# A change to a kernel

A Trainium2 kernel in Tile for eight cores. Each change is traced through the code before it is run; then its result is given, and at the end why.

## The inputs

From the reference program:

~~~python
kernel_name = 'mk_metaformer_d1_conv_nhwc256_r4_46091d'
~~~

The reference program's inputs, by name, type and shape, before any split over the cores:

~~~text
x: bfloat16 [16, 56, 56, 64]
L0_conv_W_qkv: bfloat16 [64, 192]
L0_conv_W_proj: bfloat16 [64, 64]
L0_conv_b_proj: bfloat16 [64]
L0_conv_W_k: bfloat16 [64, 64]
L0_conv_W_gt: bfloat16 [64, 64]
L0_ffn_gate_w: bfloat16 [64, 8]
L0_ffn_gate_b: bfloat16 [8]
L0_ffn_w1: bfloat16 [8, 64, 256]
L0_ffn_b1: bfloat16 [8, 256]
L0_ffn_w2: bfloat16 [8, 256, 64]
L0_ffn_b2: bfloat16 [8, 64]
~~~

## The kernel

This version passes the check below. Parts that the changes do not touch are left out, as marked.

~~~python
import numpy as np
import concourse.bass as bass
import concourse.tile as tile
from concourse import mybir
from concourse.kernels.custom_comms.mesh import tile_mesh_allgather_device
DT = mybir.dt
F32, BF16, F16, U32 = DT.float32, DT.bfloat16, DT.float16, DT.uint32
A = mybir.AluOpType
AF = mybir.ActivationFunctionType
AX = mybir.AxisListType
GROUPS = [list(range(8))]
P, T, C = 112, 28, 64
N = P * T
KEEP = N // 2
H = KEEP // 2
NS = H // P
R = KEEP - int((1.0 - 0.3) * KEEP)
UNM = H - R
MN = H + UNM
MP = 1098
Q = 122
NQ = 9
TOPK = MN // 8
NH, HD = 8, 8
SCALE = HD ** -0.5
E, FF = 8, 256
CAP = 7840
PASSES = 4
W3 = 366
# ... lines 30 to 35 left out
def kernel(tc, ins, outs):
    nc = tc.nc
    V, S, G, PE, SY = nc.vector, nc.scalar, nc.gpsimd, nc.tensor, nc.sync
    out = outs[0]
    def dbg(name, ap):
        if DBG is not None and name in DBG:
# ... lines 42 to 45 left out
    with (
        tc.tile_pool(name="const", bufs=1) as cp,
        tc.tile_pool(name="keep", bufs=1) as kp,
        tc.tile_pool(name="dram", bufs=1, space=bass.MemoryType.DRAM) as dp,
        tc.tile_pool(name="psum", bufs=1, space=bass.MemoryType.PSUM) as pp,
    ):
        def u(n=512):
# ... lines 53 to 63 stand in the diff
        tri = cp.tile([P, P], F32, name="tri")
        SY.dma_start(out=tri[:], in_=inline("c_tri", tri_np)[:])
        trit = cp.tile([P, P], F32, name="trit")
        SY.dma_start(out=trit[:], in_=inline("c_trit", tri_np.T)[:])
        ident = cp.tile([128, 128], F32, name="ident")
        SY.dma_start(out=ident[:], in_=inline("c_ident", np.eye(128))[:])
        identb = cp.tile([128, 128], BF16, name="identb")
        V.tensor_copy(out=identb[:], in_=ident[:])
        ii = cp.tile([128, 128], BF16, name="ii")
        G.dma_start(out=ii[:], in_=inline("c_ii", np.tile(np.eye(64), (2, 2)))[:])
        behind = cp.tile([P, T], F32, name="behind")
        SY.dma_start(out=behind[:], in_=inline("c_behind", np.tile(N - (np.arange(T) + 1) * P, (P, 1)))[:])
        d64 = np.arange(64)
        blk = cp.tile([64, 64], F32, name="blk")
        SY.dma_start(out=blk[:], in_=inline("c_blk", (d64[:, None] // 8 == d64[None, :] // 8) / MN)[:])
        headsum = cp.tile([64, NH], BF16, name="headsum")
        G.dma_start(out=headsum[:], in_=inline("c_headsum", d64[:, None] // 8 == np.arange(8)[None, :])[:])
# ... lines 81 to 83 left out
        SY.dma_start(out=ind[:], in_=inline("c_ind", ind_np)[:])
        identh = cp.tile([128, 128], F16, name="identh")
        V.tensor_copy(out=identh[:], in_=ident[:])
        scn = cp.tile([P, NS], F32, name="scn")
        SY.dma_start(out=scn[:], in_=inline("c_srcid", np.arange(H).reshape(NS, P).T)[:])
        isdst = cp.tile([Q, NQ], F32, name="isdst")
        SY.dma_start(out=isdst[:], in_=inline("c_isdst", (np.arange(MP) < H).reshape(NQ, Q).T)[:])
        z0c = cp.tile([128, 1], F32, name="z0c")
        V.memset(z0c[:], Z0)
        pcol = cp.tile([Q, NQ], F32, name="pcol")
        SY.dma_start(out=pcol[:], in_=inline("c_pcol", np.arange(MP).reshape(NQ, Q).T)[:])
        first8 = cp.tile([P, E], F32, name="first8")
        SY.dma_start(out=first8[:], in_=inline("c_first8", 8.0 - np.arange(8))[:].partition_broadcast(P))
# ... lines 97 to 106 left out
        before = cp.tile([128, 8], F32, name="before")
        rt = inline("c_before", (np.arange(8)[None, :] < np.arange(8)[:, None]))
        SY.dma_start(out=before[:].unsqueeze(1), in_=rt[bass.ds(pid, 1), :].partition_broadcast(128))
        wk2 = cp.tile([128, 128], BF16, name="wk2")
        wp2 = cp.tile([128, C], BF16, name="wp2")
# ... lines 112 to 118 left out
        G.dma_start(out=wgt[:], in_=ins["L0_conv_W_gt"][:, :])
# ... lines 120 to 122 left out
        V.tensor_copy(out=wkt[:], in_=wkt_ps[:64, :64])
# ... lines 124 to 128 left out
        V.tensor_copy(out=wkp[:].rearrange("c g (j r) -> c g j r", r=32)[:, :, :, 1:9], in_=wqkvb[:, 64:128].rearrange("c (g j e) -> c g j e", g=2, j=4))
        bproj = cp.tile([P, C], BF16, name="bproj")
        SY.dma_start(out=bproj[:], in_=ins["L0_conv_b_proj"][:].partition_broadcast(P))
        gb = cp.tile([P, E], BF16, name="gb")
        SY.dma_start(out=gb[:], in_=ins["L0_ffn_gate_b"][:].partition_broadcast(P))
        w1a = cp.tile([128, E, FF], BF16, name="w1a")
        V.memset(w1a[64:72, :, :], -1e30)
        SY.dma_start(out=w1a[0:64, :, :], in_=ins["L0_ffn_w1"].rearrange("e d f -> d e f"))
        SY.dma_start(out=w1a[72:128, :, :], in_=ins["L0_ffn_w1"].rearrange("e d f -> d e f")[8:64])
        for e in range(E):
            SY.dma_start(out=w1a[64 + e:65 + e, e, :], in_=ins["L0_ffn_b1"][e:e + 1, :])
        w2 = cp.tile([128, E, 2, C], BF16, name="w2")
        SY.dma_start(out=w2[:], in_=ins["L0_ffn_w2"].rearrange("e (h f) d -> f e h d", h=2))
        b2 = cp.tile([72, C], BF16, name="b2")
        SY.dma_start(out=b2[64:72, :], in_=ins["L0_ffn_b2"][:, :])
        tots = kp.tile([128, 2, E], F32, name="tots")
        st = [dict(), dict()]
        def bc_t(ap, n):
            return ap.unsqueeze(2).broadcast_to([ap.shape[0], ap.shape[1], n])
        def bc_c(ap, n):
            return ap.unsqueeze(1).broadcast_to([ap.shape[0], n, ap.shape[1]])
        def layernorm(wp, src, eps, outp, tmp):
            sm = wp.tile([P, T], F32, tag="ln_s", name="ln_s")
            V.tensor_reduce(out=sm[:], in_=src, op=A.add, axis=AX.X)
            V.tensor_scalar(out=sm[:], in0=sm[:], scalar1=1.0 / C, scalar2=None, op0=A.mult)
# ... lines 154 to 162 stand in the diff
        def split(src, hl):
            S.activation(hl[:, :, 0:C], src, AF.Copy)
            G.tensor_tensor(out=hl[:, :, C:2 * C], in0=src, in1=hl[:, :, 0:C], op=A.subtract)
        def pre(b, wp):
            d = st[b]
            xin = xins[b]
# ... lines 169 to 202 left out
            W = 10 * P
            for t in range(T):
                a0 = t * P
                n = N - a0
                mk = wp.tile([P, N], BF16, tag="rmask", name="rmask", bufs=2)
# ... lines 208 to 214 left out
                c0 = a0
                while c0 < N:
                    k, f = divmod(c0, W)
                    c1 = min(N, (k + 1) * W, k * W + (f // 512 + 1) * 512)
                    last = (min(N, (k + 1) * W, k * W + (f // 512 + 1) * 512) - 1) // P
                    PE.matmul(rk[32 * k:32 * k + 1, f:f + c1 - c0], onesb[:P, 0:1], mk[:, c0 - a0:c1 - a0], start=(t == 0), stop=(t == last), tile_position=(0, 32 * k))
                    c0 = c1
# ... lines 222 to 248 left out
            yield
            xr = dp.tile([KEEP, 2 * C], BF16, name=f"xr{b}")
            sent = []
            for t in range(T):
                i_ = G.indirect_dma_start(out=xr[:], out_offset=bass.IndirectOffsetOnAxis(ap=rku[:, t:t + 1], axis=0), in_=xhl[:, t, :], in_offset=None, oob_is_err=False)
                for o_ in sent:
# ... lines 255 to 264 stand in the diff
            yield
            kn = wp.tile([128, 2, H], F32, tag="xf", name="kn")
            rn = wp.tile([P, 2, NS], F32, tag="rn", name="rn")
            xc = []
            for half, xt in enumerate((xs, xd)):
# ... lines 270 to 297 stand in the diff
            mcol = wp.tile([P, NS], F32, tag="mcol", name="mcol")
            dcol = wp.tile([P, NS], F32, tag="dcol", name="dcol")
            for t in range(NS):
                ts_ = slice(t * P, t * P + P)
                sm = wp.tile([P, H], F32, tag="f1", name="sim", bufs=2)
                for c0, c1 in ((0, H // 2), (H // 2, H)):
                    ps = u()
# ... lines 305 to 310 stand in the diff
                V.max_index(out=i8[:], in_max=m8[:], in_values=sm[:])
                G.tensor_copy(out=mcol[:, t:t + 1], in_=m8[:, 0:1])
                G.tensor_copy(out=dcol[:, t:t + 1], in_=i8[:, 0:1])
                yield
            V.tensor_tensor(out=mcol[:], in0=mcol[:], in1=rn[:, 0, :], op=A.mult)
            md = dp.tile([H], F32, name=f"md{b}")
# ... lines 317 to 322 stand in the diff
                mk = wp.tile([P, H], BF16, tag="rmask", name="mk2", bufs=2)
                s1 = mcol[:, t:t + 1]
                if t:
                    V.tensor_scalar(out=mk[:, 0:t * P], in0=mrow[:, 0:t * P], scalar1=s1, scalar2=None, op0=A.is_ge, op1=A.add, accum_out=c3[:, t, 0:1])
                V.tensor_scalar(out=mk[:, t * P:H], in0=mrow[:, t * P:H], scalar1=s1, scalar2=None, op0=A.is_gt, op1=A.add, accum_out=c3[:, t, 1:2])
# ... lines 328 to 346 left out
            for k in range(3):
                acc = u()
                cs = slice(k * W3, k * W3 + W3)
                for t in range(NS):
                    oh = wp.tile([P, W3], BF16, tag="ohm", name="ohm", bufs=3)
                    V.tensor_scalar(out=oh[:], in0=iota_m[:, cs], scalar1=dcol[:, t:t + 1], scalar2=None, op0=A.is_equal)
                    if t == NS - 1:
                        n = min(H - k * W3, W3)
                        PE.matmul(acc[:, 0:n], ii[:], xc[1][:, k * W3:k * W3 + n], start=False, stop=False, skip_group_check=True)
                    for h in range(2):
                        PE.matmul(acc[:, 0:W3], xs2[:, h, t, :, :].rearrange("p k c -> p (k c)"), oh[:], start=(t + h == 0), stop=(t == NS - 1 and h == 1))
                        if h == 0:
                            for i in range(3):
# ... lines 360 to 379 stand in the diff
            yield
            ktok = wp.tile([Q, NQ, 64], BF16, tag="ktok", name="ktok")
            qtp = kp.tile([Q, 2, NQ, 128], F16, name=f"qtp{b}")
            G.memset(qtp[:], 0.0)
            vtok = kp.tile([Q, NQ, NH, 32], BF16, name=f"vtok{b}")
            G.memset(vtok[:], 0.0)
            G.memset(vtok[:, :, :, HD:HD + 1], 1.0)
            for i0 in range(0, NQ, 2):
                n = min(2, NQ - i0)
# ... lines 389 to 399 stand in the diff
            cov, row = u(), u()
# ... lines 401 to 410 stand in the diff
            q64, prod = qp[:, 0, :], qp[:, 1, :]
            for k in range(3):
# ... lines 413 to 442 stand in the diff
                for k in range(3):
# ... lines 444 to 449 stand in the diff
                yield
            tab = dp.tile([KEEP, 1], F32, name=f"tab{b}")
            tabv = tab[:].rearrange("(t p two) o -> p t two o", p=P, two=2)
# ... lines 453 to 455 left out
            G.memset(idc[:], -1.0)
            for t in range(T):
                G.indirect_dma_start(out=idc[:, t:t + 1], out_offset=None, in_=tab[:], in_offset=bass.IndirectOffsetOnAxis(ap=rku[:, t:t + 1], axis=0), oob_is_err=False)
            idd = dp.tile([N], F32, name=f"idd{b}")
# ... lines 460 to 484 stand in the diff
            s = thr.setdefault(hd, {})
            c_ = wp.tile([Q, NQ], F32, tag="cnt", name="cnt", bufs=8)
# ... lines 487 to 498 stand in the diff
                later.append((on_act, i, s.get("t")))
                yield
        def step(hd, p, wp):
            s = thr[hd]
            c_ = s["new"]
            t_ = wp.tile([Q, NQ], F32, tag="thr", name="thr", bufs=8)
# ... lines 505 to 508 left out
            else:
# ... lines 510 to 515 left out
                V.tensor_tensor(out=t_[:], in0=s["t"][:], in1=dl[:], op=A.add)
            s["c"], s["t"], s["dl"] = c_, t_, dl
            if p == PASSES - 1:
                b, h = divmod(hd, NH)
                g, j = divmod(h, 4)
# ... lines 521 to 580 stand in the diff
            for hd in range(heads):
                for p in range(PASSES):
                    lanes[4 * hd + 2 * p + hd % 2] = (hd, p)
            wgens = []
# ... lines 585 to 588 left out
            for slot in range(nslot):
                cur = lanes.get(slot)
                zhead = {2: (slot + 2) // 4, 3: (slot + 1) // 4, 5: (slot + 3) // 4, 6: (slot + 2) // 4}.get(slot % 8)
                if zhead is not None and zhead < heads:
                    if zhead not in zg:
                        if zhead % NH == 0:
                            start(zhead // NH)
# ... lines 596 to 604 stand in the diff
                        step(hd, p - 1, wp)
                    c_ = count(hd, p, 2 if zhead is None else 1, wp)
                acts, later[:] = later[:], []
# ... lines 608 to 622 stand in the diff
                    for _ in c_:
                        pass
                if ended:
# ... lines 626 to 680 stand in the diff
            hn = wp.tile([P, T, C], F32, tag="ex", name="hn", bufs=2)
            tmp = wp.tile([P, T, C], F32, tag="ex", name="xtmp", bufs=2)
            yield from layernorm(wp, t32[:], eps5, hn[:], tmp[:])
            hhl = wp.tile([P, T, 2 * C], BF16, tag="xp", name="hhl")
            split(hn[:], hhl)
            lg = u()
            for t0 in range(0, T, 7):
                ht = wp.tile([128, 7, P], BF16, tag="xpt", name="ht", bufs=2)
# ... lines 689 to 697 stand in the diff
            V.tensor_reduce(out=mx[:], in_=l[:], op=A.max, axis=AX.X)
            V.tensor_tensor(out=l[:], in0=l[:], in1=bc_t(mx[:], E), op=A.subtract)
            oh = lp.tile([P, T, E], F32, name=f"oh{b}")
            V.tensor_scalar(out=oh[:], in0=l[:], scalar1=0.0, scalar2=None, op0=A.is_ge)
            V.tensor_tensor(out=oh[:], in0=oh[:], in1=bc_c(first8[:], T), op=A.mult)
            fm = wp.tile([P, T], F32, tag="fm", name="fm")
# ... lines 704 to 709 stand in the diff
            d["oh"], d["pb"] = oh, pb
            cum = lp.tile([P, E, T], F32, name=f"cum{b}")
            for e in range(E):
                V.tensor_tensor_scan(out=cum[:, e, :], data0=onesf[:P, 0:T], data1=oh[:, :, e], initial=0.0, op0=A.mult, op1=A.add)
            tot = wp.tile([P, E], F32, tag="tot", name="tot")
# ... lines 715 to 724 stand in the diff
            hta = lp.tile([128, T, P], BF16, name=f"hta{b}")
            for t0 in range(0, T, 7):
# ... lines 727 to 732 stand in the diff
        def ffn(b, wp, lp):
            d = st[b]
            d["fin"] = lp.tile([P, T * C], BF16, name=f"fin{b}")
            hta = d["hta"]
            y = d["fin"][:].rearrange("p (t c) -> p t c", c=C)
            for t0 in range(0, T, 4):
                acc = u()
# ... lines 740 to 762 stand in the diff
            V.tensor_tensor(out=base[:], in0=d["pre"][:], in1=off[:P, :], op=A.add)
            if b == 1:
                V.tensor_tensor(out=base[:], in0=base[:], in1=tots[:P, 0, :], op=A.add)
            pos = wp.tile([P, T, E], F32, tag="pos", name="pos")
            V.tensor_tensor(out=pos[:], in0=d["cum"][:].rearrange("p e t -> p t e"), in1=bc_c(base[:], T), op=A.add)
            V.tensor_tensor(out=pos[:], in0=pos[:], in1=d["oh"][:], op=A.mult)
            kt = wp.tile([P, T], F32, tag="kt", name="kt")
# ... lines 770 to 773 left out
            V.tensor_tensor(out=y, in0=y, in1=d["t32"][:], op=A.add)
        def gather(b):
# ... lines 776 to 783 left out
            for r in range(8):
                eng = SY if r % 2 == 0 else S
                eng.dma_start(out=flat[2 * r + b].rearrange("(p f) -> p f", p=128), in_=every[r * N * C:(r + 1) * N * C].rearrange("(p f) -> p f", p=128))
        def chain(*gens):
            for g_ in gens:
                yield from g_
        def run(g_):
# ... lines 791 to 817 stand in the diff
            def finished(b):
                if b == 0:
# ... lines 820 to 826 stand in the diff
        wt = fill[2]
        wa_guard.__exit__(None, None, None)
        with tc.tile_pool(name="late", bufs=1, side="left") as wl:
            run(route(1, wt, wl))
            run(fill[0])
            mine = kp.tile([128, E], F32, name="mine")
            V.tensor_tensor(out=mine[:], in0=tots[:, 0, :], in1=tots[:, 1, :], op=A.add)
            alls = kp.tile([128, 8, E], F32, name="alls")
            if DBG is None:
                tile_mesh_allgather_device(tc, alls[:], mine[:], "R p f -> S p R f", replica_groups=GROUPS)
# ... lines 837 to 848 left out
~~~

## The check

Each version is built for the chip and then run in the instruction-level simulator with its race detector on. The run must end, and the outputs must be finite and agree with the reference within bounds. A version can fail by a data race, a semaphore race, a deadlock, NaN or inf, wrong values, a read of memory that it has not written, or a refusal by the build. The simulator fills memory that was never written with NaN and refuses most reads of bytes that still belong to an earlier tile. Tile gives a tile its slot at its first write; tiles of one tag take their slots in the order in which the code first writes them, while other ready work may be reordered; a deadlock over slots is found when the kernel is built.

## Change 1, to the kernel above

~~~diff
--- before.py
+++ after.py
@@ -53,11 +53,15 @@
             return pp.tile([128, 512], F32, tag="u", name="u", bufs=5)
         def u16(dt=BF16):
             return pp.tile([128, 1024], dt, tag="u", name="u16", bufs=5)
-        xins = []
-        for b in range(2):
-            xin = kp.tile([P, T, C], BF16, name=f"xin{b}")
-            (SY if b == 0 else S).dma_start(out=xin[:], in_=ins["x"][b].rearrange("h w c -> (h w) c").rearrange("(p t) c -> p t c", p=P))
-            xins.append(xin)
+        def load_x(b, pool, tag):
+            xin = pool.tile([P, T, C], BF16, tag=tag, name="xin")
+            SY.dma_start(out=xin[:], in_=ins["x"][b].rearrange("h w c -> (h w) c").rearrange("(p t) c -> p t c", p=P))
+            return xin
+        right = [tc.tile_pool(name="pre1", bufs=1, side="right")]
+        w1 = right[0].__enter__()
+        w0_guard = tc.tile_pool(name="pre0", bufs=1, side="left")
+        w0 = w0_guard.__enter__()
+        xins = [load_x(0, w0, "xin"), load_x(1, w1, "xin")]
         iota_m = cp.tile([P, MP], F16, name="iota_m")
         G.dma_start(out=iota_m[:], in_=inline("c_iota_m", np.arange(MP))[:].partition_broadcast(P))
         tri_np = (np.arange(P)[:, None] < np.arange(P)[None, :]).astype(np.float32)
@@ -154,9 +158,12 @@
             V.tensor_tensor(out=tmp, in0=src, in1=bc_t(sm[:], C), op=A.subtract)
             yield
             S.activation(outp, tmp, AF.Square)
+            yield
             vs = wp.tile([P, T], F32, tag="ln_v", name="ln_v")
             V.tensor_reduce(out=vs[:], in_=outp, op=A.add, axis=AX.X)
+            yield
             S.activation(vs[:], vs[:], AF.Sqrt, bias=eps[:P], scale=1.0 / C)
+            yield
             V.reciprocal(out=vs[:], in_=vs[:])
             V.tensor_tensor(out=outp, in0=tmp, in1=bc_t(vs[:], C), op=A.mult)
             yield
@@ -255,10 +262,10 @@
                     tc.declare_no_dep(i_.ins, o_.ins, reason="distinct rows")
                 sent.append(i_)
             xrv = xr[:].rearrange("(t p two) c -> p t two c", p=P, two=2)
-            xs = wp.tile([P, NS, 128], BF16, tag="xs", name="xs")
-            l0 = SY.dma_start(out=xs[:], in_=xrv[:, :, 0, :])
-            xd = wp.tile([P, NS, 128], BF16, tag="xd", name="xd")
-            l1 = SY.dma_start(out=xd[:], in_=xrv[:, :, 1, :])
+            xsd = wp.tile([P, 2, NS, 128], BF16, tag="xin", name="xsd")
+            xs, xd = xsd[:, 0, :, :], xsd[:, 1, :, :]
+            l0 = SY.dma_start(out=xs, in_=xrv[:, :, 0, :])
+            l1 = SY.dma_start(out=xd, in_=xrv[:, :, 1, :])
             for l_ in (l0, l1):
                 for o_ in sent:
                     tc.add_manual_dep(l_.ins, o_.ins.name, mybir.DependencyInfo(mybir.DependencyClass.Sync, mybir.DependencyReason.DATA), reason="rows written")
@@ -270,28 +277,37 @@
                 ps = u16()
                 for t in range(NS):
                     PE.transpose(ps[:, t * P:t * P + P], xt[:, t, :], identb[:P, :P])
+                yield
                 x_ = wp.tile([128, H], BF16, tag=f"xc{half}", name="xc")
                 S.activation(x_[:], ps[:, 0:H], AF.Copy)
                 xc.append(x_)
+                yield
                 for c0 in (0, H // 2):
                     kps = u()
                     PE.matmul(kps[:, 0:H // 2], wk2[:], x_[:, c0:c0 + H // 2], start=True, stop=True)
                     S.activation(kn[:, half, c0:c0 + H // 2], kps[:, 0:H // 2], AF.Copy)
+                yield
                 sq = wp.tile([64, H], F32, tag="f1", name="ksq", bufs=2)
                 S.activation(sq[:], kn[0:64, half, :], AF.Square)
+                yield
                 nps = u()
                 for t in range(NS):
                     PE.matmul(nps[:P, t:t + 1], sq[:, t * P:t * P + P], onesf[:64, 0:1], start=True, stop=True)
+                yield
                 S.activation(rn[:, half, :], nps[:P, 0:NS], AF.Sqrt)
+                yield
                 V.reciprocal(out=rn[:, half, :], in_=rn[:, half, :])
                 yield
             for t0, t1 in ((0, 4), (4, NS)):
                 bps = u()
                 for t in range(t0, t1):
                     PE.matmul(bps[:, (t - t0) * P:(t - t0 + 1) * P], rn[:, 1, t:t + 1].broadcast_to([P, 128]), ident[:P, :P], start=True, stop=True)
+                yield
                 V.tensor_tensor(out=kn[:, 1, t0 * P:t1 * P], in0=kn[:, 1, t0 * P:t1 * P], in1=bps[:, 0:(t1 - t0) * P], op=A.mult)
             kh = wp.tile([128, 3, H], BF16, tag="rmask", name="kh", bufs=2)
+            yield
             S.activation(kh[:, 0:2, :], kn[:], AF.Copy)
+            yield
             V.tensor_tensor(out=kh[0:64, 2, :], in0=kn[0:64, 1, :], in1=kh[0:64, 1, :], op=A.subtract)
             V.tensor_tensor(out=kh[64:128, 0, :], in0=kn[64:128, 0, :], in1=kh[64:128, 0, :], op=A.subtract)
             yield
@@ -305,6 +321,7 @@
                     PE.matmul(ps[:P, 0:c1 - c0], kh[:, 0, ts_], kh[:, 1, c0:c1], start=True, stop=False)
                     PE.matmul(ps[:P, 0:c1 - c0], kh[0:64, 0, ts_], kh[0:64, 2, c0:c1], start=False, stop=True)
                     S.activation(sm[:, c0:c1], ps[:P, 0:c1 - c0], AF.Copy)
+                yield
                 m8 = wp.tile([P, 8], F32, tag="m8", name="m8", bufs=2)
                 i8 = wp.tile([P, 8], U32, tag="i8", name="i8", bufs=2)
                 V.max(out=m8[:], in_=sm[:])
@@ -317,6 +334,8 @@
             SY.dma_start(out=md[:].rearrange("(t p) -> p t", p=P), in_=mcol[:])
             mrow = wp.tile([P, H], F32, tag="f1", name="mrow", bufs=2)
             SY.dma_start(out=mrow[:], in_=md[:].partition_broadcast(P))
+            for _ in range(5):
+                yield
             c3 = wp.tile([P, NS, 3], F32, tag="c3", name="c3")
             V.memset(c3[:], 0.0)
             for t in range(NS):
@@ -360,20 +379,24 @@
                                 PE.matmul(acc[:Q, 400 + i:401 + i], oh[:, i * Q:i * Q + Q], onesb[:P, 0:1], start=False, stop=(t == NS - 1), skip_group_check=True)
                     if t % 3 == 2:
                         yield
+                yield
                 rc = wp.tile([Q, 3], F32, tag="rc", name="rc", bufs=2)
                 V.tensor_tensor(out=rc[:], in0=acc[:Q, 400:403], in1=isdst[:, 3 * k:3 * k + 3], op=A.add)
                 V.tensor_scalar(out=rc[:], in0=rc[:], scalar1=1.0, scalar2=None, op0=A.max)
                 V.reciprocal(out=rc[:], in_=rc[:])
                 S.activation(xm[:, cs], acc[:, 0:W3], AF.Copy)
+                yield
                 bps = u()
                 for i in range(3):
                     PE.matmul(bps[:, i * Q:i * Q + Q], rc[:, i:i + 1].broadcast_to([Q, 128]), ident[:Q, :Q], start=True, stop=True)
+                yield
                 V.tensor_tensor(out=xm[:, cs], in0=xm[:, cs], in1=bps[:, 0:W3], op=A.mult)
                 yield
             dbg(f"xm{b}", xm[0:64, :])
             xmh = wp.tile([128, MP], BF16, tag="xmh", name="xmh")
             xbar = wp.tile([128, 1], F32, tag="xbar", name="xbar")
             S.activation(xmh[:], xm[:], AF.Copy, accum_out=xbar[:])
+            yield
             xbb = wp.tile([128, 1], BF16, tag="xbb", name="xbb")
             V.tensor_copy(out=xbb[:], in_=xbar[:])
             V.tensor_tensor(out=xmh[64:128, :], in0=xm[64:128, :], in1=xmh[64:128, :], op=A.subtract)
@@ -389,11 +412,10 @@
                 ps = u()
                 for i in range(n):
                     PE.matmul(ps[:Q, 192 * i:192 * i + 192], xmh[:, (i0 + i) * Q:(i0 + i) * Q + Q], wqkvb[:], start=True, stop=True)
+                yield
                 for i in range(n):
                     S.activation(qtp[:, :, i0 + i, :].rearrange("p g (j r) -> p g j r", r=32)[:, :, :, 1:9], ps[:Q, 192 * i:192 * i + 64].rearrange("p (g j e) -> p g j e", g=2, j=4), AF.Copy, scale=SCALE)
                     V.tensor_copy(out=vtok[:, i0 + i, :, 0:HD], in_=ps[:Q, 192 * i + 128:192 * i + 192].rearrange("p (h d) -> p h d", h=NH))
-                if i0 == 4:
-                    yield
                 S.activation(ktok[:, i0:i0 + n, :], ps[:Q, 0:192 * n].rearrange("p (i c) -> p i c", c=192)[:, :, 64:128], AF.Copy)
             yield
             d["vtok"], d["qtp"] = vtok, qtp
@@ -401,10 +423,13 @@
             for i in range(NQ):
                 PE.matmul(cov[:64, 0:64], ktok[:, i, :], ktok[:, i, :], start=(i == 0), stop=False)
                 PE.matmul(row[0:1, 0:64], onesb[:Q, 0:1], ktok[:, i, :], start=(i == 0), stop=(i == NQ - 1))
+            yield
             r1 = wp.tile([1, 2, 64], F32, tag="r1", name="r1")
             V.tensor_copy(out=r1[:, 0, :], in_=row[0:1, 0:64])
             V.tensor_scalar(out=r1[:, 1, :], in0=row[0:1, 0:64], scalar1=-1.0 / MN, scalar2=None, op0=A.mult)
+            yield
             PE.matmul(cov[:64, 0:64], r1[:, 1, :], r1[:, 0, :], start=False, stop=True)
+            yield
             sblk = wp.tile([64, 64], BF16, tag="sblk", name="sblk")
             V.tensor_tensor(out=sblk[:], in0=cov[:64, 0:64], in1=blk[:], op=A.mult)
             qp = wp.tile([64, 2, MP], BF16, tag="srow", name="qp")
@@ -413,30 +438,43 @@
                 cs = slice(k * W3, k * W3 + W3)
                 ps = u()
                 PE.matmul(ps[:64, 0:W3], wqkvb[:, 0:64], xmh[:, cs], start=True, stop=True)
+                yield
                 S.activation(q64[:, cs], ps[:64, 0:W3], AF.Copy, scale=SCALE)
+                yield
                 ps = u()
                 PE.matmul(ps[:64, 0:W3], sblk[:], q64[:, cs], start=True, stop=True)
+                yield
                 V.tensor_tensor(out=prod[:, cs], in0=ps[:64, 0:W3], in1=q64[:, cs], op=A.mult)
                 yield
             sgp = u()
             for i in range(NQ):
                 PE.matmul(sgp[:Q, i * NH:i * NH + NH], prod[:, i * Q:i * Q + Q], headsum[:], start=True, stop=True)
+            yield
             sg = kp.tile([Q, NQ, NH], F32, name=f"sg{b}")
             V.tensor_scalar(out=sg[:], in0=sgp[:Q, 0:NQ * NH].rearrange("p (i h) -> p i h", h=NH), scalar1=0.0, scalar2=None, op0=A.max)
+            yield
             S.activation(sg[:], sg[:], AF.Sqrt, bias=eps30[:Q])
+            yield
             rsg = wp.tile([Q, NQ, NH], F32, tag="rsg", name="rsg")
             V.reciprocal(out=rsg[:], in_=sg[:])
             d["sg"] = sg
             yield
             d["qn"], d["kc"] = [], []
             for g in range(2):
-                qnt = wp.tile([Q, NQ, 128], F16, tag="qnt", name="qnt")
+                qnt = wp.tile([Q, NQ, 128], F16, tag="f1", name="qnt", bufs=2)
                 G.memset(qnt[:], 0.0)
                 V.tensor_tensor(out=qnt[:].rearrange("p i (j r) -> p i j r", r=32)[:, :, :, 1:9], in0=qtp[:, g, :, :].rearrange("p i (j r) -> p i j r", r=32)[:, :, :, 1:9], in1=rsg[:, :, 4 * g:4 * g + 4].unsqueeze(3).broadcast_to([Q, NQ, 4, HD]), op=A.mult)
                 qn = kp.tile([128, MP], F16, name=f"qn{b}{g}")
-                to_rows(qnt[:], qn)
+                yield
+                for k in range(3):
+                    ps = u16(F16)
+                    for i in range(3):
+                        PE.transpose(ps[:, i * Q:i * Q + Q], qnt[:, 3 * k + i, :], identh[:Q, :Q])
+                    yield
+                    S.activation(qn[:, k * W3:k * W3 + W3], ps[:, 0:W3], AF.Copy)
                 kbp = u()
                 PE.matmul(kbp[:, 0:1], wkp[0:64, g, :], xbb[0:64, :], start=True, stop=True)
+                yield
                 kb = wp.tile([128, 1], F32, tag="kb", name="kb")
                 V.scalar_tensor_tensor(out=kb[:], in0=kbp[:, 0:1], scalar=-1.0 / MN, in1=ind[:], op0=A.mult, op1=A.add)
                 kc = kp.tile([128, MP], F16, name=f"kc{b}{g}")
@@ -444,6 +482,7 @@
                     cs = slice(k * W3, k * W3 + W3)
                     ps = u()
                     PE.matmul(ps[:, 0:W3], wkp[:, g, :], xmh[:, cs], start=True, stop=True)
+                    yield
                     S.activation(kc[:, cs], ps[:, 0:W3], AF.Identity, bias=kb[:])
                 d["qn"].append(qn)
                 d["kc"].append(kc)
@@ -460,25 +499,24 @@
             SY.dma_start(out=idd[:].rearrange("(t p) -> p t", p=P), in_=idc[:])
             d["idd"] = idd
             yield
-        def to_rows(tok, rows):
-            for k in range(3):
-                ps = u16(F16)
-                for i in range(3):
-                    PE.transpose(ps[:, i * Q:i * Q + Q], tok[:, 3 * k + i, :], identh[:Q, :Q])
-                S.activation(rows[:, k * W3:k * W3 + W3], ps[:, 0:W3], AF.Copy)
         def logits(hd, wp):
             b, h = divmod(hd, NH)
             g, j = divmod(h, 4)
             d = st[b]
-            rows = slice(32 * j, 32 * j + 9)
+            rows = slice(32 * j, 32 * j + 32)
             zs[hd] = []
+            if j not in own:
+                own[j] = wp.tile([128, MP], F16, name=f"own{j}")
+                G.memset(own[j][:], 0.0)
+            qz = own[j]
+            G.tensor_copy(out=qz[rows, :], in_=d["qn"][g][rows, :])
             for i in range(NQ):
                 z = wp.tile([Q, MP], F16, tag="z", name="z", bufs=ZB)
                 zs[hd].append(z)
                 for k in range(3):
                     c0, c1 = k * W3, min(k * W3 + W3, MN)
                     ps = u()
-                    PE.matmul(ps[:Q, 0:c1 - c0], d["qn"][g][rows, i * Q:i * Q + Q], d["kc"][g][rows, c0:c1], start=True, stop=True, tile_position=(32 * j, 0))
+                    PE.matmul(ps[:Q, 0:c1 - c0], qz[:, i * Q:i * Q + Q], d["kc"][g][:, c0:c1], start=True, stop=True)
                     S.activation(z[:, c0:c1], ps[:Q, 0:c1 - c0], AF.Copy)
                 yield
         def count(hd, p, na, wp):
@@ -487,12 +525,12 @@
             s["new"] = c_
             nd = NQ - na
             def on_act(i, t_):
-                mk = wp.tile([Q, MP], F16, tag="mka", name="mka", bufs=1)
-                S.activation(mk[:, 0:MN], zs[hd][i][:, 0:MN], AF.Sign, scale=-1.0, bias=(z0c[:Q] if p == 0 else t_[:, i:i + 1]), accum_out=c_[:, i:i + 1])
+                mk = wp.tile([Q, MP], DT.float8e4, tag="mka", name="mka", bufs=1)
+                S.activation(mk[:, 0:MN], zs[hd][i][:, 0:MN], AF.Sign, scale=-1.0, bias=(z0c[:Q] if p == 0 else t_[:, i:i + 1]), accum_out=c_[:, i:i + 1], saturate=False)
                 if i == NQ - 1:
                     G.tensor_scalar(out=c_[:, nd:NQ], in0=c_[:, nd:NQ], scalar1=-0.5, scalar2=0.5 * MN, op0=A.mult, op1=A.add)
             for i in range(nd):
-                mk = wp.tile([Q, MP], F16, tag="mk", name="mk", bufs=1)
+                mk = wp.tile([Q, MP], F16, tag="mk", name="mk", bufs=2)
                 V.tensor_scalar(out=mk[:, 0:MN], in0=zs[hd][i][:, 0:MN], scalar1=(Z0 if p == 0 else s["t"][:, i:i + 1]), scalar2=None, op0=A.is_ge, op1=A.add, accum_out=c_[:, i:i + 1])
                 yield
             for i in range(nd, NQ):
@@ -521,60 +559,75 @@
                 d = st[b]
                 V.scalar_tensor_tensor(out=d["qtp"][:, g, :, 32 * j], in0=t_[:], scalar=-1.0, in1=d["sg"][:, :, h], op0=A.mult, op1=A.mult)
                 dbg(f"thr{b}{h}", t_[:])
-        def weigh(b, g, wp):
+        def weigh(b, pair, wp):
             d = st[b]
+            g, pr = divmod(pair, 2)
+            js = (2 * pr, 2 * pr + 1)
             kc, vtok = d["kc"][g], d["vtok"]
-            if g == 0:
+            if pair == 0:
                 d["xa"] = kp.tile([Q, NQ, NH, HD], BF16, name=f"xa{b}")
             xa = d["xa"]
-            qa = wp.tile([128, MP], F16, tag="qa", name="qa", bufs=1)
-            to_rows(d["qtp"][:, g, :, :], qa)
+            qa = wp.tile([128, 2, MP], F16, tag="qa", name="qa", bufs=1)
+            G.memset(qa[:], 0.0)
+            for k in range(3):
+                ps = u16(F16)
+                for i in range(3):
+                    PE.transpose(ps[:, i * Q:i * Q + Q], d["qtp"][:, g, 3 * k + i, :], identh[:Q, :Q])
+                yield
+                for jj, j in enumerate(js):
+                    S.activation(qa[32 * j:32 * j + 32, jj, k * W3:k * W3 + W3], ps[32 * j:32 * j + 32, 0:W3], AF.Copy)
             o = pp.tile([128, 1536], F32, tag="o", name="o", bufs=1)
-            def collect(kt, kn_, pair):
-                for h, (k0, k1) in ((0, (0, 1)), (1, (0, 1)), (0, (1, 2)), (1, (1, 2)), (0, (2, 0)), (1, (2, 0))):
-                    for (j, wts), k in zip(pair, (k0, k1)):
-                        PE.matmul(o[32 * j:32 * j + 32, 512 * k:512 * k + W3], vtok[:kn_, kt, 4 * g + j, :], wts[h][:kn_, k * W3:k * W3 + W3], start=(kt == 0 and h == 0), stop=(kt == NQ - 1 and h == 1), tile_position=(0, 32 * j))
-            late = []
+            def collect(kt, kn_, wts):
+                for h, ks in ((0, (0, 1)), (1, (0, 1)), (0, (1, 2)), (1, (1, 2)), (0, (2, 0)), (1, (2, 0))):
+                    for jj, k in zip((0, 1), ks):
+                        PE.matmul(o[32 * jj:32 * jj + 32, 512 * k:512 * k + W3], vtok[:kn_, kt, 4 * g + js[jj], :], wts[jj][h][:kn_, k * W3:k * W3 + W3], start=(kt == 0 and h == 0), stop=(kt == NQ - 1 and h == 1), tile_position=(0, 32 * jj))
+            def masks(kt, kn_, es):
+                wts = []
+                for e_ in es:
+                    r_ = wp.tile([Q, MP], BF16, tag="r", name="r", bufs=4)
+                    V.tensor_scalar(out=r_[:kn_, :], in0=e_[:kn_, :], scalar1=1.0, scalar2=0.0, op0=A.subtract, op1=A.max)
+                    m_ = wp.tile([Q, MP], BF16, tag="m", name="m", bufs=4)
+                    V.tensor_scalar(out=m_[:kn_, :], in0=e_[:kn_, :], scalar1=1.0, scalar2=None, op0=A.is_ge)
+                    wts.append((r_, m_))
+                return kt, kn_, wts
+            first, late = [], []
             for kt in range(NQ):
                 kn_ = Q if kt < NQ - 1 else MN - (NQ - 1) * Q
-                for js in ((0, 1), (2, 3)):
-                    es = []
-                    for j in js:
-                        e_ = wp.tile([Q, MP], BF16, tag="e", name="e", bufs=4)
-                        es.append(e_)
+                es = []
+                for jj in range(2):
+                    e_ = wp.tile([Q, MP], BF16, tag="e", name="e", bufs=4)
+                    es.append(e_)
                     for k in range(3):
-                        for j, e_ in zip(js, es):
-                            rows = slice(32 * j, 32 * j + 9)
-                            ps = u()
-                            PE.matmul(ps[:kn_, 0:W3], kc[rows, kt * Q:kt * Q + kn_], qa[rows, k * W3:k * W3 + W3], start=True, stop=True, tile_position=(32 * j, 0))
-                            S.activation(e_[:kn_, k * W3:k * W3 + W3], ps[:kn_, 0:W3], AF.Exp)
-                    yield
-                    pair = []
-                    for j, e_ in zip(js, es):
-                        r_ = wp.tile([Q, MP], BF16, tag="r", name="r", bufs=4)
-                        V.tensor_scalar(out=r_[:kn_, :], in0=e_[:kn_, :], scalar1=1.0, scalar2=0.0, op0=A.subtract, op1=A.max)
-                        m_ = wp.tile([Q, MP], BF16, tag="m", name="m", bufs=4)
-                        V.tensor_scalar(out=m_[:kn_, :], in0=e_[:kn_, :], scalar1=1.0, scalar2=None, op0=A.is_ge)
-                        pair.append((j, (r_, m_)))
-                    if late:
-                        collect(*late.pop(0))
-                    late.append((kt, kn_, pair))
-                    yield
-            for l_ in late:
-                collect(*l_)
-            ob = wp.tile([128, MP], F32, tag="ob", name="ob", bufs=1)
+                        ps = u()
+                        PE.matmul(ps[:kn_, 0:W3], kc[:, kt * Q:kt * Q + kn_], qa[:, jj, k * W3:k * W3 + W3], start=True, stop=True)
+                        S.activation(e_[:kn_, k * W3:k * W3 + W3], ps[:kn_, 0:W3], AF.Exp)
+                yield
+                if late:
+                    collect(*late.pop(0))
+                if first:
+                    late.append(masks(*first.pop(0)))
+                first.append((kt, kn_, es))
+                yield
+            late.append(masks(*first.pop(0)))
+            collect(*late.pop(0))
+            yield
+            collect(*late.pop(0))
+            yield
+            yield
             for k in range(3):
-                S.activation(ob[:, k * W3:k * W3 + W3], o[:, 512 * k:512 * k + W3], AF.Copy)
-            for k in range(3):
+                ob = wp.tile([64, W3], F32, tag="ob", name="ob", bufs=1)
+                S.activation(ob[:], o[0:64, 512 * k:512 * k + W3], AF.Copy)
+                yield
                 ps = u()
                 for i in range(3):
-                    PE.matmul(ps[:Q, 128 * i:128 * i + 128], ob[:, (3 * k + i) * Q:(3 * k + i) * Q + Q], ident[:], start=True, stop=True)
-                ov = ps[:Q, 0:384].rearrange("p (i j s) -> p i j s", i=3, j=4)
-                rc = wp.tile([Q, 3, 4], F32, tag="orc", name="orc", bufs=2)
+                    PE.transpose(ps[:Q, 64 * i:64 * i + 64], ob[:, i * Q:i * Q + Q], ident[:64, :64])
+                yield
+                ov = ps[:Q, 0:192].rearrange("p (i j s) -> p i j s", i=3, j=2)
+                rc = wp.tile([Q, 3, 2], F32, tag="orc", name="orc", bufs=2)
                 V.reciprocal(out=rc[:], in_=ov[:, :, :, HD])
-                V.tensor_tensor(out=xa[:, 3 * k:3 * k + 3, 4 * g:4 * g + 4, :], in0=ov[:, :, :, 0:HD], in1=rc[:].unsqueeze(3).broadcast_to([Q, 3, 4, HD]), op=A.mult)
-            yield
-        zs, thr, later = {}, {}, []
+                V.tensor_tensor(out=xa[:, 3 * k:3 * k + 3, 2 * pair:2 * pair + 2, :], in0=ov[:, :, :, 0:HD], in1=rc[:].unsqueeze(3).broadcast_to([Q, 3, 2, HD]), op=A.mult)
+            yield
+        zs, thr, own, later = {}, {}, {}, []
         def attend(wp, heads, start, finished):
             nslot = 4 * heads + 5
             lanes = {}
@@ -596,9 +649,9 @@
                         zg[zhead] = logits(zhead, wp)
                 else:
                     zhead = None
-                if slot >= 21 and (slot - 21) % 16 == 0:
-                    b, g = divmod((slot - 21) // 16, 2)
-                    wgens.append((b, g, weigh(b, g, wp)))
+                if slot >= 13 and (slot - 13) % 8 == 0:
+                    b, pair = divmod((slot - 13) // 8, 4)
+                    wgens.append((b, pair, weigh(b, pair, wp)))
                 if cur:
                     hd, p = cur
                     if p:
@@ -608,15 +661,15 @@
                 for i in range(NQ):
                     if cur:
                         next(c_)
-                    if acts and i in (1, 4, 7):
+                    if acts and i in (0, 3, 6):
                         f_, k_, t_ = acts.pop(0)
                         f_(k_, t_)
-                    if zhead is not None and i % 2 == (1 if slot % 8 in (2, 5) else 0):
+                    if zhead is not None and i in ((3, 5, 7) if slot % 8 in (2, 5) else (0, 2, 3, 5, 6, 8)):
                         next(zg[zhead])
                     if wgens and (not cur or (zhead is None and (slot + i) % 2 == 0)):
                         if next(wgens[0][2], 0) == 0:
-                            b, g, _ = wgens.pop(0)
-                            if g == 1:
+                            b, pair, _ = wgens.pop(0)
+                            if pair == 3:
                                 finished(b)
                     yield
                 if cur:
@@ -626,55 +679,68 @@
                     step(*ended.pop(), wp)
                 if cur and p == PASSES - 1:
                     ended.append((hd, p))
-            wgens.append((1, 1, weigh(1, 1, wp)))
-            for b, g, w_ in wgens:
+            if len(wgens) < 1 or wgens[-1][1] < 3:
+                wgens.append((1, 3, weigh(1, 3, wp)))
+            for b, pair, w_ in wgens:
                 for _ in w_:
                     yield
-                if g == 1:
+                if pair == 3:
                     finished(b)
         def back(wp, acc, o_, op, other):
-            ct = wp.tile([64, 4 * P], F32, tag="ct", name="ct", bufs=2)
+            ct = wp.tile([64, 4 * P], F32, tag="ct", name="ct", bufs=1)
             S.activation(ct[:], acc[:64, 0:4 * P], AF.Copy)
+            yield
             ps = u()
             for k in range(4):
                 PE.transpose(ps[:P, k * C:k * C + C], ct[:, k * P:k * P + P], ident[:64, :64])
+            yield
             V.tensor_tensor(out=o_, in0=ps[:P, 0:4 * C].rearrange("p (k c) -> p k c", c=C), in1=other, op=op)
         def route(b, wp, lp):
             d = st[b]
             xa = d["xa"]
             dbg(f"xa{b}", xa[:].rearrange("p i h e -> p (i h e)"))
-            ya = wp.tile([Q, NQ, C], BF16, tag="ya", name="ya")
-            for i in range(NQ):
-                ps = u16()
-                PE.transpose(ps[:64, 0:Q], xa[:, i, :, :].rearrange("p h e -> p (h e)"), identb[:Q, :Q])
-                xt = wp.tile([64, Q], BF16, tag="xat", name="xat", bufs=2)
-                S.activation(xt[:], ps[:64, 0:Q], AF.Copy)
-                ps2 = u()
-                PE.matmul(ps2[:Q, 0:C], xt[:], wp2[0:64, :], start=True, stop=True)
-                S.activation(ya[:, i, :], ps2[:Q, 0:C], AF.Copy)
             pr = wp.tile([P, T], F32, tag="pr", name="pr")
             V.tensor_scalar(out=pr[:], in0=d["rcol"][:], scalar1=float(KEEP), scalar2=None, op0=A.is_ge)
             xp = wp.tile([P, T, 2 * C], BF16, tag="xp", name="xp")
             SY.dma_start(out=xp[:], in_=d["xhl"][:])
             G.tensor_tensor(out=xp[:], in0=xp[:], in1=bc_t(pr[:], 2 * C), op=A.mult)
-            xin = xins[b]
-            idrow = wp.tile([Q, N], F16, tag="row6", name="idrow")
+            xin = load_x(b, wp, "xin")
+            idrow = wp.tile([Q, N], F16, tag="ex", name="idrow", bufs=2)
             G.dma_start(out=idrow[:], in_=d["idd"][:].partition_broadcast(Q))
             t32 = lp.tile([P, T, C], F32, name=f"t32{b}")
             G.tensor_tensor(out=t32[:], in0=xin[:], in1=bc_c(bproj[:], T), op=A.add)
+            yield
+            ya = wp.tile([Q, NQ, C], BF16, tag="ya", name="ya")
+            for k in range(3):
+                ps = u16()
+                for i in range(3):
+                    PE.transpose(ps[:64, i * Q:i * Q + Q], xa[:, 3 * k + i, :, :].rearrange("p h e -> p (h e)"), identb[:Q, :Q])
+                yield
+                xt = wp.tile([64, W3], BF16, tag="xat", name="xat", bufs=2)
+                S.activation(xt[:], ps[:64, 0:W3], AF.Copy)
+                yield
+                ps = u()
+                for i in range(3):
+                    PE.matmul(ps[:Q, i * C:i * C + C], xt[:, i * Q:i * Q + Q], wp2[0:64, :], start=True, stop=True)
+                yield
+                S.activation(ya[:, 3 * k:3 * k + 3, :].rearrange("p i c -> p (i c)"), ps[:Q, 0:3 * C], AF.Copy)
             for t0 in range(0, T, 4):
                 xpt = wp.tile([128, 4, P], BF16, tag="xpt", name="xpt", bufs=2)
                 ps = u16()
                 for k in range(4):
                     PE.transpose(ps[:, k * P:k * P + P], xp[:, t0 + k, :], identb[:P, :P])
+                yield
                 S.activation(xpt[:].rearrange("p k n -> p (k n)"), ps[:, 0:4 * P], AF.Copy)
-                ohq = wp.tile([Q, NQ, 4 * P], BF16, tag="ex", name="ohq", bufs=2)
+                yield
                 acc = u()
                 PE.matmul(acc[:64, 0:4 * P], wp2[:], xpt[:].rearrange("p k n -> p (k n)"), start=True, stop=False)
                 for i in range(NQ):
-                    V.tensor_scalar(out=ohq[:, i, :], in0=idrow[:, t0 * P:(t0 + 4) * P], scalar1=pcol[:, i:i + 1], scalar2=None, op0=A.is_equal)
-                    PE.matmul(acc[:64, 0:4 * P], ya[:, i, :], ohq[:, i, :], start=False, stop=(i == NQ - 1))
-                back(wp, acc, t32[:, t0:t0 + 4, :], A.add, t32[:, t0:t0 + 4, :])
+                    ohq = wp.tile([Q, 4 * P], BF16, tag="ohq", name="ohq", bufs=2)
+                    V.tensor_scalar(out=ohq[:], in0=idrow[:, t0 * P:(t0 + 4) * P], scalar1=pcol[:, i:i + 1], scalar2=None, op0=A.is_equal)
+                    PE.matmul(acc[:64, 0:4 * P], ya[:, i, :], ohq[:], start=False, stop=(i == NQ - 1))
+                    if i == 4:
+                        yield
+                yield from back(wp, acc, t32[:, t0:t0 + 4, :], A.add, t32[:, t0:t0 + 4, :])
                 yield
             dbg(f"t{b}", t32[:].rearrange("p t c -> p (t c)"))
             d["t32"] = t32
@@ -689,9 +755,12 @@
                 ps = u16()
                 for k in range(7):
                     PE.transpose(ps[:, k * P:k * P + P], hhl[:, t0 + k, :], identb[:P, :P])
+                yield
                 S.activation(ht[:].rearrange("p k n -> p (k n)"), ps[:, 0:7 * P], AF.Copy)
+                yield
                 for k in range(7):
                     PE.matmul(lg[:P, (t0 + k) * E:(t0 + k) * E + E], ht[:, k, :], gw2[:], start=(t0 + k == 0), stop=(t0 + k == T - 1))
+            yield
             l = wp.tile([P, T, E], F32, tag="l", name="l")
             V.tensor_tensor(out=l[:], in0=lg[:P, 0:T * E].rearrange("p (t e) -> p t e", e=E), in1=bc_c(gb[:], T), op=A.add)
             mx = wp.tile([P, T], F32, tag="mx", name="mx")
@@ -704,6 +773,7 @@
             V.tensor_reduce(out=fm[:], in_=oh[:], op=A.max, axis=AX.X)
             V.tensor_tensor(out=oh[:], in0=oh[:], in1=bc_t(fm[:], E), op=A.is_equal)
             S.activation(l[:], l[:], AF.Exp)
+            yield
             pb = lp.tile([P, T], F32, name=f"pb{b}")
             V.tensor_reduce(out=pb[:], in_=l[:], op=A.add, axis=AX.X)
             V.reciprocal(out=pb[:], in_=pb[:])
@@ -715,10 +785,12 @@
             V.tensor_copy(out=tot[:], in_=cum[:, :, T - 1])
             ps = u()
             PE.matmul(ps[:P, 0:E], tri[:], tot[:], start=True, stop=True)
+            yield
             pre_ = lp.tile([P, E], F32, name=f"pre{b}")
             V.tensor_copy(out=pre_[:], in_=ps[:P, 0:E])
             ps = u()
             PE.matmul(ps[:, 0:E], onesf[:P, :], tot[:], start=True, stop=True)
+            yield
             V.tensor_copy(out=tots[:, b, :], in_=ps[:, 0:E])
             d["cum"], d["pre"] = cum, pre_
             V.tensor_copy(out=hhl[:, :, 64:72], in_=oh[:])
@@ -727,6 +799,7 @@
                 ps = u16()
                 for k in range(7):
                     PE.transpose(ps[:, k * P:k * P + P], hhl[:, t0 + k, :], identb[:P, :P])
+                yield
                 S.activation(hta[:, t0:t0 + 7, :].rearrange("p k n -> p (k n)"), ps[:, 0:7 * P], AF.Copy)
             d["hta"] = hta
             yield
@@ -740,23 +813,23 @@
                 rhs = hta[:, t0:t0 + 4, :].rearrange("p k n -> p (k n)")
                 PE.matmul(acc[:64, 0:4 * P], b2[64:72, :], hta[64:72, t0:t0 + 4, :].rearrange("p k n -> p (k n)"), start=True, stop=False)
                 late = []
-                for v in range(16):
-                    ps = u()
-                    e, hf = divmod(v, 2)
-                    PE.matmul(ps[:, 0:4 * P], w1a[:, e, hf * 128:hf * 128 + 128], rhs, start=True, stop=True)
-                    hm = wp.tile([128, 4 * P], BF16, tag="hm", name="hm", bufs=4)
-                    if v % 9 % 2 == 0:
-                        S.activation(hm[:], ps[:, 0:4 * P], AF.Relu)
-                    else:
-                        V.tensor_scalar(out=hm[:], in0=ps[:, 0:4 * P], scalar1=0.0, scalar2=None, op0=A.max)
-                    late.append((e, hf, hm))
-                    if len(late) > 2 or v == 15:
-                        while late and (len(late) > 2 or v == 15):
-                            e, hf, hm = late.pop(0)
-                            PE.matmul(acc[:64, 0:4 * P], w2[:, e, hf, :], hm[:], start=False, stop=(e == E - 1 and hf == 1))
-                    if v % 4 == 3:
-                        yield
-                back(wp, acc, y[:, t0:t0 + 4, :], A.mult, bc_t(d["pb"][:, t0:t0 + 4], C))
+                for v0 in range(0, 20, 4):
+                    now = []
+                    for v in range(v0, min(v0 + 4, 16)):
+                        ps = u()
+                        e, hf = divmod(v, 2)
+                        PE.matmul(ps[:, 0:4 * P], w1a[:, e, hf * 128:hf * 128 + 128], rhs, start=True, stop=True)
+                        hm = wp.tile([128, 4 * P], BF16, tag="hm", name="hm", bufs=8)
+                        if v % 9 % 2 == 0:
+                            S.activation(hm[:], ps[:, 0:4 * P], AF.Relu)
+                        else:
+                            V.tensor_scalar(out=hm[:], in0=ps[:, 0:4 * P], scalar1=0.0, scalar2=None, op0=A.max)
+                        now.append((e, hf, hm))
+                    for e, hf, hm in late:
+                        PE.matmul(acc[:64, 0:4 * P], w2[:, e, hf, :], hm[:], start=False, stop=(e == E - 1 and hf == 1))
+                    late = now
+                    yield
+                yield from back(wp, acc, y[:, t0:t0 + 4, :], A.mult, bc_t(d["pb"][:, t0:t0 + 4], C))
         def finish(b, off, wp):
             d = st[b]
             base = wp.tile([P, E], F32, tag="base", name="base")
@@ -791,27 +864,25 @@
             for _ in g_:
                 pass
         gen = [None, None]
-        right = [tc.tile_pool(name="pre1", bufs=1, side="right")]
-        w1 = right[0].__enter__()
         gen[1] = pre(1, w1)
         ordered = {mybir.EngineType.PE, mybir.EngineType.Activation, mybir.EngineType.DVE}
         def steps(g_, n):
             for _ in range(n):
                 next(g_, None)
-        if True:
-            with tc.tile_pool(name="pre0", bufs=1, side="left") as w0:
-                gen[0] = pre(0, w0)
-                steps(gen[0], 3)
-                steps(gen[1], 3)
-                steps(gen[0], 16)
-                steps(gen[1], 7)
-                for _ in range(8):
-                    steps(gen[0], 1)
-                    steps(gen[1], 1)
-                run(gen[0])
+        gen[0] = pre(0, w0)
+        steps(gen[0], 6)
+        steps(gen[1], 6)
+        steps(gen[0], 16)
+        steps(gen[1], 3)
+        for _ in range(12):
+            steps(gen[0], 2)
+            steps(gen[1], 1)
+        run(gen[0])
+        w0_guard.__exit__(None, None, None)
+        with tc.manual_schedule(engines=ordered):
             wa_guard = tc.tile_pool(name="attn", bufs=1, side="left")
             wa = wa_guard.__enter__()
-            fill = [gen[1], 5]
+            fill = [gen[1], 2]
             def start(b):
                 if b == 1:
                     run(gen[1])
@@ -820,7 +891,7 @@
                     right[0].__exit__(None, None, None)
                     right[0] = tc.tile_pool(name="tail", bufs=1, side="right")
                     wt = right[0].__enter__()
-                    fill[:] = [chain(route(0, wt, wt), ffn(0, wt, wt)), 8, wt]
+                    fill[:] = [chain(route(0, wt, wt), ffn(0, wt, wt)), 2, wt]
             for i, _ in enumerate(attend(wa, 2 * NH, start, finished)):
                 if i % fill[1] == 0:
                     next(fill[0], None)
~~~

### Trace

1. Hunks in order.
- `load_x`: `xin` moves from `kp` to `w0`/`w1`, tag "xin". Pools "pre1" and "pre0" open earlier.
- `layernorm`: three yields more.
- `xs`, `xd` become halves of `xsd`, tag "xin".
- Yields through the similarity, merge and q/k code, some holding a "u" PSUM tile.
- `qnt` moves to tag "f1". `to_rows` is inlined.
- `logits`: 128-row operand `own{j}` instead of 9 rows with a tile position.
- `count`: `mka` in fp8, `mk` with 2 slots.
- `weigh`: by head pair, new `qa`, `o`, `ob`, `xa` indices.
- `attend`: new timing of acts, logits and weigh.
- - `back` and `route`: yields, reloaded `xin`, `idrow` in tag "ex", `ohq` per `i`.
- `ffn`: groups of four, `hm` 8 slots.
- Driver: new step counts, and `tc.manual_schedule(engines=ordered)` around attention.

2. `xin`. `[P, T, C]` bf16 takes 28·64·2 = 3584 bytes. NS = 784/112 = 7, so `xsd` takes 2·7·128·2 = 3584. With one slot, does `xsd` wait on a reader of `xin` that comes later? The printed later reader was `xin = xins[b]` in `route`, now `load_x(b, wp, "xin")`, which fetches from `ins["x"]`. The `xs` and `xd` views keep their shapes, so `xt[:, t, :]` indexes as before. Closed.

3. Step counts. `layernorm` gained 3 yields, and the first two counts went from 3 to 6. Batch 1 then takes 6 + 3 + 12 = 21, which is the old 3 + 7 + 8 = 18 plus 3. Batch 0 runs to its end either way. The relative position of batch 1 at attention is kept.

4. "u" slots, five of them, under in-order engines. Can tiles held over yields use up all five? Batch 1 of `pre` holds at most `cov` and `row` together; the merge `acc` is last read by the copy to `xm` before `bps` is written. `weigh` holds one transpose tile. `logits` yields only after its three copies. In the tail, `route` holds `lg` plus one, and `ffn` holds `acc` plus none after the Relu. That is three at worst, with two circulating. Each circulating tile is read by an instruction written straight after its matmul. No cycle.

5. `logits`. `own[j]` is memset over 128 rows once, then rows 32j..32j+31 are copied from `qn`. `qn` is written over all 128 rows, from `qnt` that is memset and filled at 1:9. Is every other product zero? The other rows of `qz` are 0, and `kc` has all 128 rows written by the Identity activation, finite. Rows 9..31 of the group are zero in `qnt`. The sum equals the nine-row product. Head hd+4 overwrites the same rows with the same j; Tile orders that after the earlier matmuls, since both use one tile.

6. Slots of `z`. Logits calls per head were 4 + 5, and are now 3 + 6 = 9. For slots 5 and 6, heads 0 and 1 hold 18 and head 2 adds three in slot 5: 21, where the old code reached 22. In slot 6, at i = 0, four are written and one is counted off: 21. At i = 3: six written, four off: 20. At i = 8: nine written, eight off: 19. Does the ordered Activation queue add a cycle? In slot 5 the Sign work from slot 4 is at i = 0 and 3, and at i = 3 `f_(k_, t_)` is written before `next(zg[zhead])`. The thresholds that the slot 6 counts need are therefore ahead of the z copies. `ZB` itself is in an unprinted line; the need is lower than before, so nothing printed fails.

7. Counting. Pass results of slot s come from `later` run in slot s+1, and `step(hd, p - 1, wp)` runs in s+2. For the last pass the `ended` step runs at the end of s+1. Head 1 ends in slot 11, its step is in slot 12, and `weigh(0, 0)` is registered in slot 13. The threshold column of `qtp` is written before the transposes. `mka` holds only -1, 0 or 1, exact in fp8; the Trainium skill says the accumulator adds fp32 results, so the count does not depend on the output type. Whether `saturate=False` is required is not printed; nothing shown refuses it.

8. `weigh` values. `qa` is memset whole, then `qa[32 * j:32 * j + 32, jj, ...]` is filled for the two j of the pair; other rows multiply by 0. `o` uses quadrants 0 and 1, banks 0 to 2, with `start` at kt = 0, h = 0 in each bank and quadrant once. The skill's PSUM page makes groups in different quadrants of one bank independent, so jj = 1 does not clear jj = 0. `ob` is 64×366, and three transposes fill 3·64 = 192 columns, read as i=3, j=2, s=32. Heads 2·pair and 2·pair+1 equal 4g + js. The columns agree.

9. `weigh` tags. At kt = 1, `e` has 2 waiting and 2 new: four. Masks of kt−1 are made after collect of kt−2, so `r` and `m` hold two pairs at most, and at the end late holds kt 7 and 8: four again. `late.append(masks(...))` comes before both collects, within four slots. Does the DVE wait on the PE wrongly? A mask at kt = 3 reuses slots of kt 0, collected at kt = 2. Earlier in every order.

10. `weigh` pacing. One pair yields 3 + 18 + 3 + 6 + 1 = 31 times, and slots 0, 1, 4, 7 of eight give 5+4+5+4 = 18 calls. A backlog grows. Does lateness break anything? The list is drained in order; registrations reach slot 61 as (1,2), so (1,3) is appended. `finished(0)` may come late, but `start(1)` has run `gen[1]` to its end, and `fill[2]` is set before it is read. Slow, not wrong.

11. `route` and `ffn`. "ex" has 2 slots: `idrow`, then `xtmp`, then `hn`, which needs `idrow` free; its last read is in the loop before. `hm`: four late plus four now = 8; v0 = 16 has no new tiles and collects the last four with stop at e = 7, hf = 1. `xat` is 366 wide, three transposes of 122. `back` is called with `yield from` in both places.

12. Space. Attention adds about 8784 (`own`) + 2196 (`qa`) + 2196 (`mk`), minus 1098 and 2928; `kp` gives back 7168, `qnt` 2304. No growth. The tail loses `row6` at 6272 and gains 3584 twice with small changes. No growth.

13. Weighing. The riskiest access is the z write on the ordered Activation queue, closed by the act-before-logits order and the lower peak of 21. What remains is the builder's handling of the ordered region and of the fp8 output. The forecast is a pass.

Verdict before the run: it passes the check (chance of passing: 71 in 100).

### Result

The version deadlocked.

~~~text
concourse.bass_interp.DeadlockException: Deadlock detected!
Tile xp_9465 (needed by I-9466, InstDMACopy from kernel.py::705) is waiting for a slot of tag 'xp' (without tag= or offset=, a tile's tag is its name) of pool 'tail' (bufs=1); all of that tag's slots are held by hhl_9135.
Tile ohq_9523 (needed by I-9524, InstTensorScalarPtr from kernel.py::739) is waiting for a slot of tag 'ohq' (without tag= or offset=, a tile's tag is its name) of pool 'tail' (bufs=2); all of that tag's slots are held by ohq_9517, ohq_9520.
If the tiles on a line above must be live at the same time, raise bufs= for their tag or give some of them another tag.
Core 0, ins I-9467, InstTensorTensor from kernel.py::706 deadlocked waiting for instruction I-9466, InstDMACopy from kernel.py::705 to complete in instruction I-9467
Core 0, ins I-9510, InstMatmult from kernel.py::731 deadlocked waiting for instruction I-9467, InstTensorTensor from kernel.py::706 to complete in instruction I-9510
Core 0, ins I-9511, InstMatmult from kernel.py::731 deadlocked waiting for instruction I-9467, InstTensorTensor from kernel.py::706 to complete in instruction I-9511
Core 0, ins I-9511, InstMatmult from kernel.py::731 deadlocked waiting for instruction I-9510, InstMatmult from kernel.py::731 to start in instruction I-9511
Core 0, ins I-9512, InstMatmult from kernel.py::731 deadlocked waiting for instruction I-9510, InstMatmult from kernel.py::731 to start in instruction I-9512
Core 0, ins I-9513, InstMatmult from kernel.py::731 deadlocked waiting for instruction I
~~~

## Trying a fix

The tag xp of pool tail has one slot. In `route`, `xp` is written before `hhl`, so hhl_9135 is batch 0's and xp_9465 is batch 1's, from `run(route(1, wt, wl))`. The four pairs of batch 0 need 4·32 = 128 `next` calls on `wgens`, reached only about slot 64, so `finished(0)` comes late. About 67 fill steps remain; `hhl` is made after some 57, and `route(0)` needs about 74. It is therefore suspended with `hhl` still to be read when `route(1)` is written. Its remaining transposes are written behind batch 1's "u" tiles, which wait on xp_9465; ohq_9523 is stuck behind the same matmuls. The `weigh` pacing set this off. The repair tried here finishes the suspended generator before batch 1's.

~~~diff
--- before.py
+++ after.py
@@ -899,6 +899,6 @@
         wa_guard.__exit__(None, None, None)
         with tc.tile_pool(name="late", bufs=1, side="left") as wl:
+            run(fill[0])
             run(route(1, wt, wl))
-            run(fill[0])
             mine = kp.tile([128, E], F32, name="mine")
             V.tensor_tensor(out=mine[:], in0=tots[:, 0, :], in1=tots[:, 1, :], op=A.add)
~~~

Every later reader of batch 0's `hhl`, and all of `ffn(0)`, is now written before the first tile of `route(1)`, so tags shared in pool tail turn over in code order. No tile or pool grows, and `mine` still follows both totals. The risk is a second fault that the deadlock hid: values from the fp8 `mka`, a race in the ordered region, or the left-out tail. The message names no other waiting tag, which favours a pass. Chance of passing: 84 in 100.

The patched version was refused by the build.

~~~text
AssertionError: kernel uses fp8 or fp4 data, an int8 or uint8 matmul operand or a block-scaled matmul, none of which is allowed: InstActivation.float8e4
assert not 'InstActivation.float8e4'
~~~

### A second try, on top of the first

The first try closed the deadlock: the message names no tile and refuses a dtype instead, a fault it had hidden. `InstActivation.float8e4` is the output of the Sign activation in `on_act`, where change 1 made `mka` a `DT.float8e4` tile; no other printed tile has an fp8 type. Step 7 showed the values exact but left the refusal open. Only `accum_out` of that activation is used, so the tile may be F16 again, and `saturate=False`, which came with fp8, goes too. A separate F16 slot would add 2196 − 1098 = 1098 bytes to pool attn, where spare room is not printed. `mk` has the same shape and is equally write-only, so `mka` can share its tag: two slots, 4392 bytes, where the failing version has 5490.

~~~diff
--- before.py
+++ after.py
@@ -526,6 +526,6 @@
             nd = NQ - na
             def on_act(i, t_):
-                mk = wp.tile([Q, MP], DT.float8e4, tag="mka", name="mka", bufs=1)
-                S.activation(mk[:, 0:MN], zs[hd][i][:, 0:MN], AF.Sign, scale=-1.0, bias=(z0c[:Q] if p == 0 else t_[:, i:i + 1]), accum_out=c_[:, i:i + 1], saturate=False)
+                mk = wp.tile([Q, MP], F16, tag="mk", name="mka", bufs=2)
+                S.activation(mk[:, 0:MN], zs[hd][i][:, 0:MN], AF.Sign, scale=-1.0, bias=(z0c[:Q] if p == 0 else t_[:, i:i + 1]), accum_out=c_[:, i:i + 1])
                 if i == NQ - 1:
                     G.tensor_scalar(out=c_[:, nd:NQ], in0=c_[:, nd:NQ], scalar1=-0.5, scalar2=0.5 * MN, op0=A.mult, op1=A.add)
~~~

No printed tile is fp8 any more, and the space of pool attn falls by 1098 bytes. Sharing the tag adds waits between VectorE and ScalarE in the ordered region. Each such wait is on the single writer of a tile written earlier in the code, so it cannot close a cycle with the queues. The threshold reads stay ordered as before. The remaining risk is a wrong value or a race that neither build reached, and the left-out lines. Chance of passing: 85 in 100.

The patched version passed the check.

The pass confirms that the new order and the dtype change suffice together, without a run on a chip. The patch cures the deadlock but adds more order than needed: by the printed code completing `route(0)` would do, while all of `ffn(0)` is now written ahead of `route(1)`. Sharing `mk` gives up the Sign output's own slot. The first forecast's "names no other waiting tag" is false: the message also names `ohq`.

## Why change 1 failed

Tile gives the slots of a tag in the order of first writes in the code, and a slot stays taken until all accessors of its tile are done, including those written later. In the passing kernel `route(0)` had few yields and an earlier start, so it was over before `route(1)`. The second rule is the build's: it refuses fp8 data even in an activation output that nothing reads. In the passing kernel `mka` was F16.

On a chip. The build stops while the instructions are being ordered, so no program exists and nothing reaches a chip.

The trace in hindsight. Step 10 failed. It noticed that a "backlog grows" and that "`finished(0)` may come late", then closed with "Slow, not wrong" after checking the order of the drain, the last registration, `start(1)` and `fill[2]`, but not how far `route(0)` would have come. Carrying its own 31 yields and 18 calls per eight slots on to the remaining fill calls, and counting the yields of `route`, would have shown about 67 calls against the 73 that the last transposes of `hhl` need.

Step 11 treated the tail tags within one `route` and never two at once; `xp` with one slot, shared by `xp` and `hhl`, was not examined. Step 4's "No cycle" is false for the same reason: it counted the "u" tiles held over yields, but not that the remaining transposes of batch 0's `hhl` get their "u" tiles only after those of `route(1)`, which wait on `xp`. Step 13 consequently named the `z` write as the riskiest access.

Step 7 proved the fp8 values exact and asked about `saturate=False`, but not whether the build allows the dtype. Step 13 listed the fp8 output as open, and that was the second fault.

Step 12's first "No growth" is also false once the tail pool is open: it credits `qnt`, which lies in the `pre` pools that are closed by then, and without it the printed sizes grow by about 2 KB. Its second "No growth" is off as well: with `row6`, `xin`, `hm`, `ct`, `xat`, `ex` and `ohq` counted, the printed tail tiles grow by about 80 bytes. No message shown names space. The patched version takes 1098 bytes less in pool `attn`, so its pass alone does not prove that the unpatched sizes fit.

To carry over. When yields are added to a generator that is drained in the background, count its calls against those left before another generator takes the same pool's tags, and count the slots that both need at once. A late finish puts the last reads of a held tile behind the next request for its slot. For a narrower scratch dtype, ask whether the build allows it as well as whether its values are exact.
